# A change to a kernel

A Trainium2 kernel in raw Bass. Each change is traced through the code before it is run; then its result is given, and at the end why.

## The inputs

From the reference program:

~~~python
kernel_name = 'mk_xattn_ffn_d1_seqx_r8_38d9ca'
~~~

The reference program's inputs, by name, type and shape:

~~~text
x: float32 [8, 256, 256]
ctx_2048: float32 [8, 1601, 256]
L0_xattn_W_fc: float32 [256, 256]
L0_xattn_b_fc: float32 [256]
L0_xattn_W_q: float32 [256, 256]
L0_xattn_b_q: float32 [256]
L0_xattn_W_k: float32 [256, 256]
L0_xattn_b_k: float32 [256]
L0_xattn_W_v: float32 [256, 256, 1, 1]
L0_xattn_b_v: float32 [256]
L0_ffn_gate_w: float32 [256, 8]
L0_ffn_base_gate_up: float32 [256, 1024]
L0_ffn_base_down: float32 [512, 256]
L0_ffn_expert_gate_up: float32 [8, 256, 1024]
L0_ffn_expert_down: float32 [8, 512, 256]
~~~

## The kernel

This version passes the check below. Parts that the changes do not touch are left out, as marked.

~~~python
from contextlib import ExitStack
import concourse.bass as bass
from concourse import mybir
F32 = mybir.dt.float32
F32R = mybir.dt.float32r
I32 = mybir.dt.int32
U32 = mybir.dt.uint32
ALU = mybir.AluOpType
ACT = mybir.ActivationFunctionType
AX = mybir.AxisListType
P = 128
B = 8
# ... lines 13 to 17 left out
DH = D // H
PAIRS = H // 2
EPS = 1e-5
QT = NQ // P
KT = -(-NK // P)
GROUPS = 4
GP = PAIRS // GROUPS
GQ = 2 * GP * QT
PHASES = B * GROUPS
VS = DH + 1
GV = 2 * GP * VS
VW = GV + 32 - VS
CHUNKS = [(0, 384, 0), (384, 384, 0), (768, 384, 0), (1151, 450, 1)]
CW = max(w for _, w, _ in CHUNKS)
# ... lines 32 to 34 left out
SCORES = len(RANGES) * GQ
BANKS = 3
def key_rows(kt):
    return min(P, NK - kt * P)
def chunk_tiles(c):
    last = KT if c == len(CHUNKS) - 1 else 3 * c + 3
    return [(kt, kt * P - CHUNKS[c][0], key_rows(kt)) for kt in range(3 * c, last)]
STEP = [
    ["p 0", "0 xturn 0", "p 1"],
# ... lines 44 to 61 stand in the diff
        row = []
        for text in step:
            words = text.split()
            g = int(words.pop(0)) if words[0].isdigit() else None
            kind, arg = words[0], int(words[1]) if len(words) > 1 else 0
            if kind == "S":
                kind, arg = ("S1", n) if n < SCORES else ("S2", n - SCORES)
                n += 1
            row.append((g, kind, arg))
        items.append(row)
    assert n == SCORES + AHEAD, n
    return items
ITEMS = phase_items()
NO_BANK = ("chi", "fhi", "xchi", "V", "prev", "accout")
def active(b, g, kind):
    p = GROUPS * b + g
    if kind in ("f", "chi", "fhi"):
# ... lines 79 to 85 stand in the diff
    if kind[0] == "x":
        return b + 1 < B
    if kind in ("out", "prev", "accout"):
        return p > 0
    return True
def items_of(b, g, s):
    return [(kind, arg) for at, kind, arg in ITEMS[s] if at in (None, g) and active(b, g, kind)]
PRE = [("chi", 0, 0), ("f", 0, 0), ("f", 0, 1), ("xturn", 0, 0), ("xturn", 0, 1), ("xchi", 0, 0), ("chi", 1, 0),
       ("fhi", 0, 0), ("xfc", 0, 0), ("f", 1, 0), ("f", 1, 1), ("chi", 2, 0), ("xp", 0, 0),
       ("p", 0, 0), ("p", 0, 1), ("v", 0, 0), ("v", 0, 1), ("fhi", 1, 0), ("xres", 0, 0),
       ("f", 2, 0), ("f", 2, 1), ("chi", 3, 0), ("p", 1, 0), ("p", 1, 1), ("v", 1, 0), ("v", 1, 1), ("fhi", 2, 0),
       ("f", 3, 0), ("f", 3, 1), ("chi", 4, 0), ("p", 2, 0), ("p", 2, 1), ("v", 2, 0), ("v", 2, 1), ("fhi", 3, 0)]
PRE += [("f", 4, 0), ("S", 0, 0), ("f", 4, 1), ("chi", 5, 0), ("S", 0, 1), ("p", 3, 0), ("S", 0, 2), ("p", 3, 1),
        ("S", 0, 3), ("v", 3, 0), ("S", 0, 4), ("v", 3, 1), ("fhi", 4, 0), ("S", 0, 5), ("S", 0, 6), ("S", 0, 7)]
# ... lines 100 to 106 stand in the diff
        self.n, self.later, self.bank = n, later, n % BANKS
    def count(self, value, each):
        return value if self.later is None else value + each * self.later
    def full(self):
        return self.count(self.n + 1, UNITS)
    def out(self):
        return self.count(self.n // BANKS + 1, UNITS // BANKS)
    def free(self):
        return self.count(self.n // BANKS, UNITS // BANKS)
PRE_AT = {u: n for n, u in enumerate([u for u in PRE if u[0] not in NO_BANK])}
PRE_UNITS = len(PRE_AT)
BODY_AT, AT_END = {}, PRE_UNITS
for _b in range(B):
    for _g in range(GROUPS):
        for _s in range(KT):
            for _kind, _arg in items_of(_b, _g, _s):
                if _kind not in NO_BANK:
# ... lines 124 to 130 stand in the diff
    return Unit(PRE_AT[u])
def body_unit(b, at, g, kind, arg):
    n = BODY_AT[at, g, kind, arg]
    return Unit(n) if isinstance(b, int) else Unit(n, b - at)
def layer_statistics(dve, t, x, count, a, b):
    for i in range(a, b):
        op = dve.bn_stats(t.stats[:, i, :], x[:, i - a, :])
        count(op, i == b - 1)
    for i in range(a, b):
        op = dve.bn_aggr(t.mv[:, i, :], t.stats[:, i, :])
        count(op, i == b - 1)
def attention(nc, t, x, ctx_t, x1, gate_up, down, w_at, slot_x, sums):
# ... lines 143 to 145 left out
    with ExitStack() as ctx:
        def sb(name, shape, dt):
            return ctx.enter_context(nc.sbuf_tensor(name, shape, dt))
        def sem(name):
            return ctx.enter_context(nc.semaphore(name))
        raw = t.raw
        chi = sb("chi", [P, KC, CW], F32R)
        clo = sb("clo", [P, KC, CW], F32R)
        fc = sb("fc", [P, KC, CW], F32)
        fhi = sb("fhi", [P, KC, CW], F32R)
# ... lines 156 to 163 left out
        xparts = sb("xparts", [P, 2, KC, NQ], F32R)
        resx = sb("resx", [P, QT, D], F32)
        res = sb("res", [P, QT, D], F32)
        prob = t.prob
        accsb = sb("accsb", [P, NQ], F32)
# ... lines 169 to 176 stand in the diff
        acc = ctx.enter_context(nc.psum_tensor("acc", [P, 512], F32))
        side = [ctx.enter_context(nc.psum_tensor(f"side{i}", [P, 512], F32)) for i in range(BANKS)]
        side_full = sem("side_full")
        side_free = [sem(f"side_free{i}") for i in range(BANKS)]
        raw_in, xin_in = t.raw_in, t.xin_in
# ... lines 182 to 186 left out
        parts_out = sem("parts_out")
        v_out = sem("v_out")
        first_in = [sem(f"first_in{c}") for c in range(len(CHUNKS))]
        kst_in = [sem(f"kst_in{g}") for g in range(GROUPS)]
        qst_in = [sem(f"qst_in{g}") for g in range(GROUPS)]
# ... lines 192 to 197 stand in the diff
        acc_out = sem("acc_out")
        rec_done = sem("rec_done")
        x1_ready = sem("x1_ready")
        x1_out = sem("x1_out")
        res_in = sem("res_in")
# ... lines 203 to 221 left out
        ones_done = sem("ones_done")
# ... lines 223 to 229 left out
        def after(eng, s, value):
            if known(value):
                eng.wait_ge(s, value)
        def unit_full(eng, u):
            eng.wait_ge(side_full, u.full())
        def unit_out(eng, u):
            eng.wait_ge(side_free[u.bank], u.out())
        def bank_free(eng, u):
            after(eng, side_free[u.bank], u.free())
        def pe_turn_x(pe, u, b, k):
            pe.wait_ge(xn_done, QT * b + QT)
            bank_free(pe, u)
            for q in range(QT):
                mm = pe.transpose(side[u.bank][:, q * P:(q + 1) * P], xn[:, q, k * P:(k + 1) * P], t.ident[:, :])
            mm.then_inc(side_full, 1)
        def pe_fc_x(pe, u, b):
            pe.wait_ge(xlo_done, b + 1)
            bank_free(pe, u)
            for m in range(KC):
                i = 0
                for k in range(KC):
                    for wt, mov in ((t.whi, xhi), (t.whi, xlo), (t.wlo, xhi)):
                        mm = pe.matmul(side[u.bank][:, m * NQ:(m + 1) * NQ], wt[:, 0, k, m * P:(m + 1) * P],
                                       mov[:, k, :], start=(i == 0), stop=(i == 3 * KC - 1))
                        i += 1
            mm.then_inc(side_full, 1)
        def pe_proj_x(pe, u, u_fc):
            unit_out(pe, u_fc)
            bank_free(pe, u)
            for m in range(KC):
                for k in range(KC):
                    mm = pe.matmul(side[u.bank][:, m * NQ:(m + 1) * NQ], t.wq[:, k, m * P:(m + 1) * P], xfc[:, k, :],
                                   start=(k == 0), stop=(k == KC - 1))
            mm.then_inc(side_full, 1)
        def pe_resid_x(pe, u):
            bank_free(pe, u)
            for q in range(QT):
                for k in range(KC):
                    mm = pe.transpose(side[u.bank][:, q * D + k * P:q * D + (k + 1) * P],
                                      xfc[:, k, q * P:(q + 1) * P], t.ident[:, :])
            mm.then_inc(side_full, 1)
        def pe_half(pe, u, c, m, wi, hi, lo):
            bank_free(pe, u)
            w = CHUNKS[c][1]
            i = 0
            for k in range(KC):
                for wt, mov in ((t.whi, hi), (t.whi, lo), (t.wlo, hi)):
                    mm = pe.matmul(side[u.bank][:, 0:w], wt[:, wi, k, m * P:(m + 1) * P], mov[:, k, 0:w],
                                   start=(i == 0), stop=(i == 3 * KC - 1))
                    i += 1
            mm.then_inc(side_full, 1)
        def pe_fc(pe, u, q, c, m):
            pe.wait_ge(lo_c, q + 1)
            pe_half(pe, u, c, m, 0, chi, clo)
        def pe_proj(pe, u, q, c, m):
            pe.wait_ge(lo_f, q + 1)
            pe_half(pe, u, c, m, 1, fhi, flo)
        def pe_val(pe, u, q, c, i):
            pe.wait_ge(lo_f, q + 1)
            bank_free(pe, u)
            for j, (_, o, rows) in enumerate(chunk_tiles(c)[2 * i:2 * i + 2]):
                n = 0
                for k in range(KC):
                    for a, wt in ((fhi, t.whi), (fhi, t.wlo), (flo, t.whi)):
                        mm = pe.matmul(side[u.bank][0:rows, j * D:(j + 1) * D], a[:, k, o:o + rows], wt[:, 2, k, :],
                                       start=(n == 0), stop=(n == 3 * KC - 1))
                        n += 1
            mm.then_inc(side_full, 1)
        def pe_stack_in(pe, b, g):
            pe.wait_ge(kst_in[g], 48 * (b if g < 2 else b + 1))
            pe.wait_ge(qst_in[g], 96 * (b + 1))
        def pe_score(pe, u, g, n):
            bank_free(pe, u)
            r, hq = divmod(n, GQ)
            o, w = RANGES[r]
# ... lines 305 to 314 stand in the diff
            for q in range(QT):
                mm = pe.transpose(side[u.bank][:, q * P:(q + 1) * P], accsb[:, q * P:(q + 1) * P], t.ident[:, :])
# ... lines 317 to 323 stand in the diff
                mm = pe.matmul(into[0:rows, i * 2 * NQ:(i + 1) * 2 * NQ],
                               t.kst[0:97, GP * g + i, s * P:s * P + rows],
                               t.qst[0:97, GP * g + i, :], start=True, stop=True)
            mm.then_inc(st_full, 1)
        def pe_values(pe, p, b, g, kt):
            rows = key_rows(kt)
            pe.wait_ge(exp_done, KT * p + kt + 1)
            if kt == 0:
                pe.wait_ge(v_in[g], 32 * (b + 1))
                after(pe, acc_out, p)
# ... lines 334 to 337 left out
        def act_exp(act, p, g, s):
            rows = key_rows(s)
            act.wait_ge(st_full, KT * p + s + 1)
            after(act, pv_done, KT * (p - 1) + s + 1)
            act.activation(prob[0:rows, s, :], st[(KT * g + s) % 2][0:rows, :], ACT.Exp,
                           scale=float(DH) ** -0.5).then_inc(exp_done, 1)
        def act_turned_x(act, u, b, k):
            unit_full(act, u)
            after(act, xlo_done, b)
            act.activation(xr[:, k, :], side[u.bank][:, 0:NQ], ACT.Copy).then_inc(side_free[u.bank], 1)
        def act_high_x(act, u_turn):
            for u in u_turn:
                unit_out(act, u)
            act.activation(xhi[:, :, :], xr[:, :, :], ACT.Copy).then_inc(xhi_done, 1)
        def act_fc_x(act, u):
            unit_full(act, u)
            for m in range(KC):
                op = act.activation(xfc[:, m, :], side[u.bank][:, m * NQ:(m + 1) * NQ], ACT.Relu,
                                    bias=t.bias[:, 0, m:m + 1])
            op.then_inc(side_free[u.bank], 1)
        def act_proj_x(act, u, b):
            unit_full(act, u)
            after(act, q_out, 16 * b)
            for m in range(KC):
                op = act.activation(xparts[:, 0, m, :], side[u.bank][:, m * NQ:(m + 1) * NQ], ACT.Identity,
                                    bias=t.bias[:, 1, m:m + 1])
            op.then_inc(xphi_done, 1)
        def act_chunk_high(act, q, c):
            w = CHUNKS[c][1]
            act.wait_ge(raw_in, 16 * (q + 1))
            act.activation(chi[:, :, 0:w], raw[:, :, 0:w], ACT.Copy).then_inc(hi_c, 1)
        def act_fc(act, u, q, c, m):
            w = CHUNKS[c][1]
            unit_full(act, u)
            after(act, lo_f, q)
            act.activation(fc[:, m, 0:w], side[u.bank][:, 0:w], ACT.Relu, bias=t.bias[:, 0, m:m + 1])\
               .then_inc(side_free[u.bank], 1)
        def act_fc_high(act, u_fc, c):
            w = CHUNKS[c][1]
            for u in u_fc:
                unit_out(act, u)
            act.activation(fhi[:, :, 0:w], fc[:, :, 0:w], ACT.Copy).then_inc(hi_f, 1)
        def act_proj(act, u, q, c, m):
            w = CHUNKS[c][1]
            unit_full(act, u)
            after(act, parts_out, 32 * q)
            act.activation(parts[:, 0, m, 0:w], side[u.bank][:, 0:w], ACT.Identity, bias=t.bias[:, 2, m:m + 1])\
               .then_inc(phi_done, 1)
        def act_val(act, u, b, c, i):
            tiles = chunk_tiles(c)[2 * i:2 * i + 2]
            unit_full(act, u)
            after(act, v_out, 16 * (VALUE_STORES * b + 2 * c))
            same = len(tiles) == 2 and tiles[1][2] == P
            for j, k in [(0, 2)] if same else [(j, 1) for j in range(len(tiles))]:
                rows = tiles[j][2]
                dst = vst[0:rows, 2 * i + j:2 * i + j + k, :].rearrange("p k (h s) -> p k h s", s=VS)
# ... lines 394 to 404 stand in the diff
                mean, rstd = t.mv[:, bass.ds(QT * b + q, 1), 0], t.rstd[:, bass.ds(QT * b + q, 1)]
                dve.tensor_scalar(xn[:, q, :], xin[:, q, :], mean, rstd, ALU.subtract, ALU.mult).then_inc(xn_done, 1)
        def dve_proj_x(dve, u, b):
            dve.wait_ge(xphi_done, b + 1)
            for m in range(KC):
                op = dve.scalar_tensor_tensor(xparts[:, 1, m, :], in0=side[u.bank][:, m * NQ:(m + 1) * NQ],
                                              scalar=t.bias[:, 1, m:m + 1], in1=xparts[:, 0, m, :].bitcast(F32),
                                              op0=ALU.add, op1=ALU.subtract)
            op.then_inc(side_free[u.bank], 1)
        def dve_resid_x(dve, u, b):
            unit_full(dve, u)
            after(dve, res_in, b)
            dve.tensor_tensor(resx[:, :, :], side[u.bank][:, :].rearrange("p (q d) -> p q d", q=QT), xin[:, :, :],
                              ALU.add).then_inc(side_free[u.bank], 1)
        def dve_proj(dve, u, q, c, m):
            w = CHUNKS[c][1]
            dve.wait_ge(phi_done, KC * q + m + 1)
            dve.scalar_tensor_tensor(parts[:, 1, m, 0:w], in0=side[u.bank][:, 0:w], scalar=t.bias[:, 2, m:m + 1],
                                     in1=parts[:, 0, m, 0:w].bitcast(F32), op0=ALU.add, op1=ALU.subtract)\
               .then_inc(side_free[u.bank], 1)
        def dve_score(dve, u, p, n):
            r, hq = divmod(n, GQ)
            if n == 0:
                after(dve, mx_done, p - 1)
            unit_full(dve, u)
            dve.tensor_reduce(mx[:, p % 2, hq, r:r + 1], side[u.bank][:, 0:RANGES[r][1]], AX.X, ALU.max)\
               .then_inc(side_free[u.bank], 1)
# ... lines 432 to 438 stand in the diff
            dve.tensor_copy(accsb[:, :], acc[:, 0:NQ]).then_inc(acc_out, 1)
        def dve_out(dve, u, p, b, g):
            unit_full(dve, u)
            o = side[u.bank][:, 0:NQ].rearrange("p (q j s) -> p q j s", q=QT, s=32)
            dve.reciprocal(rec[:, :, :], o[:, :, :, DH]).then_inc(rec_done, 1)
            dve.wait_ge(rec_done, p + 1)
            dve.tensor_tensor(att, o[:, :, :, 0:DH], rec[:, :, :].unsqueeze(3).broadcast_to([P, QT, 4, DH]),
                              ALU.mult).then_inc(side_free[u.bank], 1)
            unit_out(dve, u)
# ... lines 448 to 451 left out
        def pool_chunk_low(pool, q, c):
            w = CHUNKS[c][1]
            pool.wait_ge(hi_c, q + 1)
            pool.tensor_tensor(clo[:, :, 0:w], raw[:, :, 0:w], chi[:, :, 0:w].bitcast(F32), ALU.subtract)\
                .then_inc(lo_c, 1)
        def pool_fc_low(pool, q, c):
            w = CHUNKS[c][1]
            pool.wait_ge(hi_f, q + 1)
            pool.tensor_tensor(flo[:, :, 0:w], fc[:, :, 0:w], fhi[:, :, 0:w].bitcast(F32), ALU.subtract)\
# ... lines 461 to 465 left out
        def pool_residual(pool, b, u_resid):
            after(pool, x1_out, 16 * b)
            unit_out(pool, u_resid)
# ... lines 469 to 483 left out
        def sp_load_piece(sp, p):
            e, i = weight_piece(p)
            after(sp, piece_out, 32 * p)
# ... lines 487 to 496 left out
        def sp_load_x(sp, b, u_resid):
            unit_out(sp, u_resid)
# ... lines 499 to 504 left out
        def sp_store_keys(sp, u, b, c, m):
            o, w, lead = CHUNKS[c]
            unit_out(sp, u)
            sp.dma_start(parts_at[b][:, m * P:(m + 1) * P, o + lead:o + w].rearrange("q p n -> p q n"),
                         parts[:, :, m, lead:w].bitcast(F32)).then_inc(parts_out, 16)
        def sp_store_queries(sp, u, b):
            unit_out(sp, u)
            sp.dma_start(q_at[b].rearrange("q (k p) n -> p (q k) n", p=P),
                         xparts[:, :, :, :].rearrange("p q k n -> p (q k) n").bitcast(F32)).then_inc(q_out, 16)
        def sp_store_values(sp, u_val, b, c):
            tiles = chunk_tiles(c)
            unit_out(sp, u_val[0])
            sp.dma_start(v_at[b][:, tiles[0][0]:tiles[0][0] + 2, :], vst[:, 0:2, :]).then_inc(v_out, 16)
            unit_out(sp, u_val[1])
# ... lines 519 to 522 left out
        def sp_load_queries(sp, b, g):
            if g == 0:
                sp.wait_ge(q_out, 16 * (b + 1))
            pairs = slice(GP * g, GP * g + GP)
            for i, part in enumerate((0, 0, 1)):
                for j in range(2):
                    r = 16 * j
                    sp.dma_start(t.qst[32 * i + r:32 * i + r + 16, pairs, j * NQ:(j + 1) * NQ].bitcast(F32),
                                 rows_of(q_at, b, part)[r:r + 16, pairs, :]).then_inc(qst_in[g], 16)
        def sp_load_keys(sp, b, g, o, end, s):
            pairs = slice(GP * g, GP * g + GP)
# ... lines 534 to 539 left out
            sp_load_keys(sp, b, g, 0, NK, kst_in[g])
            sp_load_queries(sp, b, g)
        def sp_load_values(sp, b, g):
            if g == 0:
                sp.wait_ge(v_out, 16 * VALUE_STORES * (b + 1))
            cols = slice(GV * g, GV * (g + 1))
# ... lines 546 to 555 stand in the diff
        def behind(b, g, n):
            return (b + (g + n) // GROUPS, (g + n) % GROUPS)
        def before(b, g):
            return (b, g - 1) if g else (b - 1, GROUPS - 1)
        def batches(eng, body):
            for b in range(B):
                body(b, b)
        def resid_unit(b, at):
            if at == 0:
                return before_unit(("xres", 0, 0))
            return body_unit(b - 1, at - 1, 1, "xres", 0) if isinstance(b, int) else                 Unit(BODY_AT[1, 1, "xres", 0] - UNITS, b - 1)
        def last_scores(units):
            return list({u.bank: u for u in units}.values())
        def pre_scores(p):
            return last_scores([before_unit(u) for u in PRE if u[0] == "S" and u[1] == p])
        def body_scores(b, at, g):
            return last_scores([body_unit(b, at, g, "S1", n) for n in range(AHEAD, SCORES)])
        with nc.Block() as block:
            @block.sync
            def _(sp):
# ... lines 576 to 583 left out
                sp.wait_ge(ones_done, 1)
                sp.dma_start(t.kst[96:97, :, :].rearrange("p a n -> p (a n)").bitcast(F32), t.ones).then_inc(ones_in, 16)
# ... lines 586 to 588 left out
                sp_store_queries(sp, before_unit(("xp", 0, 0)), 0)
                sp.wait_ge(zero_done, 1)
                sp.wait_ge(set_done, 5)
                for q in range(FIRST_CHUNKS):
                    b, c = divmod(q, len(CHUNKS))
                    for m in range(KC):
                        sp_store_keys(sp, before_unit(("p", q, m)), b, c, m)
                    sp_store_values(sp, [before_unit(("v", q, i)) for i in range(2)], b, c)
# ... lines 597 to 599 left out
                        o, w, lead = CHUNKS[c]
                        sp.wait_ge(parts_out, 32 * (q + 1))
                        for g in range(2):
                            sp_load_keys(sp, 0, g, o + lead, o + w, first_in[c])
                    if q in (0, 2):
                        sp_load_queries(sp, 0, q // 2)
# ... lines 606 to 612 stand in the diff
                        new_batch = behind(b, g, 2)[1] == 0
                        if last + 2 < PHASES and not new_batch:
                            sp_load_group(sp, *behind(b, g, 2))
                        if last + 1 < PHASES:
                            sp_load_values(sp, *behind(b, g, 1))
                        if 0 < p - WEIGHTS_FROM <= WEIGHT_PIECES:
                            sp_store_piece(sp, p - WEIGHTS_FROM - 1)
                        if g == 2 and at + 2 < B:
                            sp_load_x(sp, b + 2, body_unit(b, at, 1, "xres", 0))
                        if active(at, g, "p"):
                            cb, c = behind(b, g, 5)
                            for m in range(KC):
                                sp_store_keys(sp, body_unit(b, at, g, "p", m), cb, c, m)
                        if last + 2 < PHASES and new_batch:
                            sp_load_group(sp, *behind(b, g, 2))
                        if active(at, g, "v"):
                            cb, c = behind(b, g, 5)
                            sp_store_values(sp, [body_unit(b, at, g, "v", i) for i in range(2)], cb, c)
                        if 0 <= p - WEIGHTS_FROM < WEIGHT_PIECES:
                            sp_load_piece(sp, p - WEIGHTS_FROM)
                        if last + 7 < PHASES:
                            sp_load_chunk(sp, p + 7, *behind(b, g, 7))
                        if g == 0 and at > 0:
                            sp_store(sp, b - 1)
# ... lines 637 to 643 stand in the diff
                sp.wait_ge(empty_out, 16 * (SLOT_PARTS + 1))
                sp.wait_ge(x1_out, 16 * B)
            @block.gpsimd
            def _(pool):
                pool.memset(t.ident[:, :], 0.0).then_inc(set_done, 1)
                pool.memset(t.half[:, :], -0.5).then_inc(set_done, 1)
                pool.wait_ge(set_done, 2)
                pool.affine_select(out=t.ident[:, :], in_=t.ident[:, :], compare_op=ALU.not_equal, fill=1.0,
# ... lines 652 to 670 left out
                def body(b, at):
                    for g in range(GROUPS):
                        p = GROUPS * b + g
                        c = behind(b, g, 6)[1]
                        if active(at, g, "chi"):
# ... lines 676 to 678 left out
                        if active(at, g, "fhi"):
# ... lines 680 to 688 left out
            def _(act):
# ... lines 690 to 694 left out
                for kind, q, arg in PRE:
                    b, c = divmod(q, len(CHUNKS))
                    if kind == "xturn":
                        act_turned_x(act, before_unit((kind, q, arg)), 0, arg)
                    elif kind == "xchi":
                        act_high_x(act, [before_unit(("xturn", 0, k)) for k in range(KC)])
                    elif kind == "xfc":
                        act_fc_x(act, before_unit((kind, q, arg)))
                    elif kind == "xp":
                        act_proj_x(act, before_unit((kind, q, arg)), 0)
                    elif kind == "chi":
                        act_chunk_high(act, q, c)
                        if q == 0:
                            for i in range(3):
                                act.wait_ge(w_in[i], 16)
                                act.activation(t.whi[:, i, :, :], t.wraw[:, i, :, :], ACT.Copy).then_inc(w_hi_done, 1)
                            act.wait_ge(small_in, 16 * (len(t.bias_in) + 2))
                    elif kind == "f":
                        act_fc(act, before_unit((kind, q, arg)), q, c, arg)
                    elif kind == "fhi":
                        act_fc_high(act, [before_unit(("f", q, m)) for m in range(KC)], c)
                    elif kind == "p":
# ... lines 717 to 724 stand in the diff
                        p = GROUPS * b + g
                        for s in range(KT):
                            act_exp(act, p, g, s)
                            for kind, arg in items_of(at, g, s):
                                if kind == "xchi":
                                    act_high_x(act, [body_unit(b, at, g, "xturn", k) for k in range(KC)])
                                elif kind == "chi":
                                    act_chunk_high(act, p + 6, behind(b, g, 6)[1])
                                elif kind == "fhi":
                                    act_fc_high(act, [body_unit(b, at, g, "f", m) for m in range(KC)],
                                                behind(b, g, 6)[1])
                                elif kind == "xturn":
                                    act_turned_x(act, body_unit(b, at, g, kind, arg), b + 1, arg)
                                elif kind == "xfc":
                                    act_fc_x(act, body_unit(b, at, g, kind, arg))
                                elif kind == "xp":
                                    act_proj_x(act, body_unit(b, at, g, kind, arg), b + 1)
                                elif kind == "f":
                                    act_fc(act, body_unit(b, at, g, kind, arg), p + 6, behind(b, g, 6)[1], arg)
                                elif kind == "p":
# ... lines 745 to 756 stand in the diff
                    def step(op, wait):
                        done[0] += 1
                        op.then_inc(s, 1)
                        if wait:
                            dve.wait_ge(s, done[0])
                    return step
                dve.wait_ge(xin_in, 16)
                layer_statistics(dve, t, xin, count(first_stats), 0, QT)
# ... lines 765 to 772 left out
                layer_statistics(dve, t, t.xrest, count(rest_stats), QT, B * QT)
                dve.tensor_scalar(t.vare[:, QT:], t.mv[:, QT:, 1], EPS, None, ALU.add).then_inc(rest_var, 1)
                for kind, q, arg in PRE:
                    if kind == "xp":
                        dve_proj_x(dve, before_unit((kind, q, arg)), 0)
                    elif kind == "xres":
                        dve_resid_x(dve, before_unit((kind, q, arg)), 0)
                    elif kind == "p":
                        dve_proj(dve, before_unit((kind, q, arg)), q, q % len(CHUNKS), arg)
                    elif kind == "S":
                        dve_score(dve, before_unit((kind, q, arg)), q, arg)
# ... lines 784 to 786 left out
                def body(b, at):
                    for g in range(GROUPS):
# ... lines 789 to 791 left out
                        for s in range(KT):
                            for kind, arg in items_of(at, g, s):
                                if kind == "xp":
                                    dve_proj_x(dve, body_unit(b, at, g, kind, arg), b + 1)
                                elif kind == "xres":
                                    dve_resid_x(dve, body_unit(b, at, g, kind, arg), b + 1)
                                elif kind == "p":
                                    dve_proj(dve, body_unit(b, at, g, kind, arg), p + 5, behind(b, g, 5)[1], arg)
                                elif kind in ("S1", "S2"):
                                    dve_score(dve, body_unit(b, at, g, kind, arg), p + int(kind[1]), arg)
                                    if arg == SCORES - 1:
                                        dve_max(dve, body_scores(b, at, g), p + 1)
                                elif kind == "accout":
                                    dve_acc_out(dve, p - 1)
                                elif kind == "out":
                                    dve_out(dve, body_unit(b, at, g, kind, arg), p - 1, *before(b, g))
# ... lines 808 to 811 left out
            def _(pe):
                for kind, q, arg in PRE:
                    c = q % len(CHUNKS)
                    if kind == "xturn":
                        pe.wait_ge(set_done, 3)
                        pe_turn_x(pe, before_unit((kind, q, arg)), 0, arg)
                    elif kind == "xfc":
                        pe_fc_x(pe, before_unit((kind, q, arg)), 0)
                    elif kind == "xp":
                        pe_proj_x(pe, before_unit((kind, q, arg)), before_unit(("xfc", 0, 0)))
                    elif kind == "xres":
                        pe_resid_x(pe, before_unit((kind, q, arg)))
                    elif kind == "f":
                        if q == 0:
                            pe.wait_ge(w_lo_done, 1)
                        pe_fc(pe, before_unit((kind, q, arg)), q, c, arg)
                    elif kind == "p":
                        if q == 0:
                            pe.wait_ge(w_lo_done, 3)
                        pe_proj(pe, before_unit((kind, q, arg)), q, c, arg)
                    elif kind == "v":
                        pe_val(pe, before_unit((kind, q, arg)), q, c, arg)
                    elif kind == "S":
                        if arg == 0:
                            pe.wait_ge(qst_in[q], 96)
                        if q == 0 and arg == 0:
                            pe.wait_ge(first_in[0], 96)
# ... lines 839 to 846 stand in the diff
                    for g in range(GROUPS):
                        p = GROUPS * b + g
                        for s in range(KT):
                            pe_transposed_scores(pe, p, g, s)
                            for kind, arg in items_of(at, g, s):
                                if kind == "V":
                                    pe_values(pe, p, b, g, arg)
                                elif kind == "prev":
                                    pe_values(pe, p - 1, *before(b, g), arg)
                                elif kind == "xturn":
                                    pe_turn_x(pe, body_unit(b, at, g, kind, arg), b + 1, arg)
                                elif kind == "xfc":
                                    pe_fc_x(pe, body_unit(b, at, g, kind, arg), b + 1)
                                elif kind == "xp":
                                    pe_proj_x(pe, body_unit(b, at, g, kind, arg), body_unit(b, at, 0, "xfc", 0))
                                elif kind == "xres":
                                    pe_resid_x(pe, body_unit(b, at, g, kind, arg))
                                elif kind == "f":
                                    pe_fc(pe, body_unit(b, at, g, kind, arg), p + 6, behind(b, g, 6)[1], arg)
                                elif kind == "p":
                                    pe_proj(pe, body_unit(b, at, g, kind, arg), p + 5, behind(b, g, 5)[1], arg)
                                elif kind == "v":
                                    pe_val(pe, body_unit(b, at, g, kind, arg), p + 5, behind(b, g, 5)[1], arg)
                                elif kind in ("S1", "S2"):
                                    ahead = behind(b, g, 1 if kind == "S1" else 2)
# ... lines 872 to 879 stand in the diff
                for kt in range(8, KT):
                    pe_values(pe, PHASES - 1, B - 1, GROUPS - 1, kt)
                pe_out(pe, Unit(AT_END), PHASES - 1)
I = 512
E = 8
# ... lines 885 to 910 left out
def ffn(nc, ident, x1, w_at, slot_x, acc, gate_w, out):
    with ExitStack() as ctx:
        def sb(name, shape, dt=F32):
            return ctx.enter_context(nc.sbuf_tensor(name, shape, dt))
        def sem(name):
            return ctx.enter_context(nc.semaphore(name))
        def bank(name):
            return ctx.enter_context(nc.psum_tensor(name, [P, 512], F32))
# ... lines 919 to 928 left out
        count = sb("count", [P, E])
# ... lines 930 to 940 left out
        with ExitStack() as lent:
            def lend(name, shape, dt=F32):
                return lent.enter_context(nc.sbuf_tensor(name, shape, dt))
# ... lines 944 to 964 left out
        below, ones = [ranking[:, 2 + i, 0:P] for i in range(2)]
# ... lines 966 to 977 left out
        pg = [bank(f"pg{i}") for i in range(2)]
        pu = [bank(f"pu{i}") for i in range(2)]
        py = [bank(f"py{i}") for i in range(4)]
# ... lines 981 to 1033 left out
        def after(eng, s, value):
            if value > 0:
                eng.wait_ge(s, value)
# ... lines 1037 to 1040 left out
        def shared_product(eng, c, f):
# ... lines 1042 to 1047 left out
            after(eng, hl_done, n - 1)
# ... lines 1049 to 1064 left out
        with nc.Block() as block:
            @block.sync
            def _(sp):
# ... lines 1068 to 1079 left out
                def load_rows(n):
                    after(sp, yg_out, 16 * (n - XG + 1))
# ... lines 1082 to 1097 left out
            def _(pool):
                pool.memset(half[:, :], -0.5).then_inc(consts, 1)
                pool.memset(ones, 1.0).then_inc(consts, 1)
                pool.wait_ge(consts, 2)
                pool.affine_select(out=below, in_=ones, compare_op=ALU.is_gt, fill=0.0,
# ... lines 1103 to 1125 left out
                for k in range(TOP):
                    after(pool, rows_out, 16 * T * k)
# ... lines 1128 to 1134 left out
                for n in range(SLOT_TILES):
                    pool.wait_ge(yg_done, n + 1)
                    after(pool, yg_out, 16 * n)
# ... lines 1138 to 1142 left out
            def _(dve):
# ... lines 1144 to 1183 left out
                link(dve.tensor_reduce(top[:, :], logits, AX.X, ALU.max))
                dve.tensor_tensor(ex[:, :, :], logits, by_token(top), ALU.subtract).then_inc(sub_done, 1)
                dve.wait_ge(gate_exp, 1)
                link(dve.tensor_reduce(top[:, :], ex[:, :, :], AX.X, ALU.add))
# ... lines 1188 to 1196 left out
                link(dve.tensor_reduce(rank[:, :, :], beats[:, :, :, :].rearrange("p t a b -> p t b a"), AX.X,
# ... lines 1198 to 1201 left out
                link(dve.tensor_reduce(top[:, :], comb[:, :, :], AX.X, ALU.add))
# ... lines 1203 to 1215 left out
                link(dve.tensor_copy(count[:, :], upto[:, T - 1, :]))
                link(dve.tensor_tensor(pick[:, :, :], count[:, :].unsqueeze(1).broadcast_to([P, T, E]),
                                       iota16[:, :].unsqueeze(2).broadcast_to([P, T, E]), ALU.is_gt))
                link(dve.tensor_reduce(tiles[0][:, :], pick[:, :, :].rearrange("p t e -> p e t"), AX.X, ALU.add))
# ... lines 1220 to 1228 left out
                link(dve.tensor_reduce(expert_f[:, :], ends[:, :, :], AX.X, ALU.add))
# ... lines 1230 to 1238 left out
                for k in range(TOP):
                    for src, dst in ((slot, slot_f), (comb, weight)):
                        link(dve.scalar_tensor_tensor(pick[:, :, :], in0=rank[:, :, :], scalar=float(k + 1),
                                                      in1=src[:, :, :], op0=ALU.is_equal, op1=ALU.mult))
                        link(dve.tensor_reduce(dst[:, :, k], pick[:, :, :], AX.X, ALU.add))
# ... lines 1244 to 1265 left out
                def product(n):
                    dve.wait_ge(sg_done, n + 1)
                    dve.wait_ge(up_full, n + 1)
                    after(dve, hg_turned, n)
                    dve.tensor_tensor(hg[:, :], sg[:, :], pu[0][:, :], ALU.mult).then_inc(hg_done, 1)
                def scaled(n):
                    dve.wait_ge(yg_full, n + 1)
                    after(dve, yg_out, 16 * (n - YG + 1))
# ... lines 1274 to 1287 left out
            def _(act):
                def high_rows(c):
                    for i in range(c * TQ, (c + 1) * TQ):
                        act.wait_ge(turned, i + 1)
                        act.activation(xh[:, :, i * P:(i + 1) * P],
                                       turn[i % 4][:, 0:D].rearrange("p (k q) -> p k q", k=KC), ACT.Copy)\
                           .then_inc(xh_done, 1)
                def copy_logits(c):
                    act.wait_ge(logit_full, c + 1)
                    act.activation(lt[c][:, :], py[2 + c % 2][0:E, :], ACT.Copy).then_inc(lt_done, 1)
                act.wait_ge(gw_in, 16)
                act.activation(gwh[:, :, :], gw[:, :, :], ACT.Copy).then_inc(gwh_done, 1)
# ... lines 1300 to 1306 left out
                def shared_high(c, f):
                    n = FT * c + f
                    act.wait_ge(mul_done, n + 1)
                    after(act, y_full, TQ * c)
                    act.activation(hh[:, f, :], hf[f % 2][:, :], ACT.Copy).then_inc(hh_done, 1)
                def copy_y(c):
                    for q in range(TQ):
                        i = TQ * c + q
                        act.wait_ge(y_full, i + 1)
                        after(act, y_done, i - 1)
                        act.activation(y_copy[q % 2], py[q % 2][:, 0:D], ACT.Copy).then_inc(y_copied, 1)
                for c in range(TC):
                    for f in range(FT):
                        n = FT * c + f
                        act.wait_ge(g_full, n + 1)
                        after(act, mul_done, n - 1)
                        act.activation(sil[f % 2][:, :], pg[f % 2][:, :], ACT.Silu).then_inc(sil_done, 1)
                        if c < POOL_TC:
                            act.activation(up_copy[f % 2][:, :], pu[f % 2][:, :], ACT.Copy).then_inc(up_copied, 1)
# ... lines 1326 to 1330 left out
                def turn_x(n):
                    act.wait_ge(xg_turned, n + 1)
                    after(act, up_full, n - 1)
                    act.activation(xgh[n % 2][:, :, :], py[0][:, 0:D].rearrange("p (k q) -> p k q", k=KC), ACT.Copy)\
                       .then_inc(xgh_done, 1)
                def turn_h(n):
                    act.wait_ge(hg_turned, n + 1)
                    after(act, yg_full, n)
                    act.activation(hgh[:, :, :], pu[1][:, :].rearrange("p (f q) -> p f q", f=FT), ACT.Copy)\
# ... lines 1340 to 1344 left out
                for n in range(SLOT_TILES):
                    act.wait_ge(gate_full, n + 1)
                    after(act, hg_done, n)
# ... lines 1348 to 1354 left out
            def _(pe):
                def turn_rows(c):
                    for i in range(c * TQ, (c + 1) * TQ):
                        pe.wait_ge(n_done, i + 1)
                        after(pe, xl_done, i - 3)
                        for k in range(KC):
                            mm = pe.transpose(turn[i % 4][:, k * P:(k + 1) * P], rows[:, i, k * P:(k + 1) * P],
                                              ident[:, :])
                        mm.then_inc(turned, 1)
                def logits(c):
                    pe.wait_ge(xl_done, TQ * (c + 1))
                    after(pe, lt_done, c - 1)
# ... lines 1367 to 1382 left out
                for i in range(T):
                    mm = pe.transpose(py[2][:, i * E:(i + 1) * E], lt[i // TQ][:, i % TQ * P:(i % TQ + 1) * P],
                                      ident[0:E, 0:E])
                mm.then_inc(lt_turned, 1)
                def gate_up(c, f):
                    n = FT * c + f
                    after(pe, mul_done, n - 1)
# ... lines 1390 to 1398 left out
                def counts():
# ... lines 1400 to 1403 left out
                    pe.matmul(py[3][:, T * E:2 * T * E], ones, sel_all, start=True, stop=True)\
                      .then_inc(count_full, 1)
                def down(c):
                    pe.wait_ge(hl_done, FT * (c + 1))
                    for q in range(TQ):
                        n = TQ * c + q
                        after(pe, y_done, n - 1)
# ... lines 1411 to 1428 left out
                def turn_x(n):
                    pe.wait_ge(xg_in[n % XG], 16 * (n // XG + 1))
                    after(pe, xgl_done, n)
                    for k in range(KC):
                        mm = pe.transpose(py[0][:, k * P:(k + 1) * P], xg[:, n % XG, k * P:(k + 1) * P], ident[:, :])
                    mm.then_inc(xg_turned, 1)
                def turn_h(n):
                    pe.wait_ge(hg_done, n + 1)
                    after(pe, hgl_done, n)
                    for f in range(FT):
                        mm = pe.transpose(pu[1][:, f * P:(f + 1) * P], hg[:, f * P:(f + 1) * P], ident[:, :])
# ... lines 1440 to 1456 left out
                def down_half(n, w):
                    pe.wait_ge(hgl_done, n + 1)
                    after(pe, yg_done, n)
# ... lines 1460 to 1473 left out
                for n in range(SLOT_TILES):
                    pe.wait_ge(xgl_done, n + 1)
                    after(pe, sg_done, n - 1)
# ... lines 1477 to 1483 left out
                    after(pe, hg_done, n)
# ... lines 1485 to 1494 left out
def attend(nc, x, ctx_t, w_fc, b_fc, w_q, b_q, w_k, b_k, w_v, b_v, x1, ident, gate_up, down, w_at, slot_x, acc):
    with ExitStack() as ctx:
        def sb(name, shape, dt):
            return ctx.enter_context(nc.sbuf_tensor(name, shape, dt))
        t = Kept()
        t.kst = sb("kst", [P, PAIRS, NK], F32R)
        t.qst = sb("qst", [P, PAIRS, 2 * NQ], F32R)
# ... lines 1502 to 1512 left out
        t.ident = ident
# ... lines 1514 to 1523 left out
        t.ones = lent[0:PAIRS, o + 3 * KC * D:o + 3 * KC * D + NK]
# ... lines 1525 to 1529 left out
def program(nc, x, ctx_t, w_fc, b_fc, w_q, b_q, w_k, b_k, w_v, b_v, gate_w, gate_up, down, out):
# ... lines 1531 to 1534 left out
    with nc.sbuf_tensor("ident", [P, P], F32) as ident:
        attend(nc, x, ctx_t, w_fc, b_fc, w_q, b_q, w_k, b_k, w_v, b_v, x1, ident, gate_up, down, w_at, slot_x, acc)
        ffn(nc, ident, x1, w_at, slot_x, acc, gate_w, out)
# ... lines 1538 to 1560 left out
~~~

## The check

Each version is built for the chip and then run in the instruction-level simulator with its race detector on. The run must end, and the outputs must be finite and agree with the reference within bounds. A version can fail by a data race, a semaphore race, a deadlock, NaN or inf, wrong values, a read of memory that it has not written, or a refusal by the build. The simulator fills memory that was never written with NaN and refuses most reads of bytes that still belong to an earlier tile.

## Change 1, to the kernel above

~~~diff
--- before.py
+++ after.py
@@ -44,18 +44,18 @@
     ["S", "v 0", "S", "0 xturn 1"],
     ["S"],
     ["S", "S", "v 1", "S", "chi", "S"],
-    ["S", "S", "prev 8", "prev 9", "prev 10", "prev 11", "prev 12", "accout", "S", "0 xchi"],
+    ["S", "S", "prev 8", "prev 9", "prev 10", "prev 11", "prev 12", "accout", "max", "S", "0 xchi"],
     ["S", "S", "f 0", "S", "S"],
     ["S", "f 1", "S", "S"],
     ["fhi", "S", "out", "V 0", "V 1", "S"],
     ["S", "S", "0 xfc"],
     ["S", "S"],
-    ["1 xp", "S", "1 xres", "V 2", "V 3", "V 4", "V 5", "tm", "S"],
+    ["1 xp", "S", "1 xres", "V 2", "V 3", "V 4", "V 5", "max", "S"],
     ["S", "S"],
     ["S", "S", "V 6", "V 7", "S", "S", "S"],
 ]
 ORDER = [x for step in STEP for x in step]
-AHEAD = ORDER[ORDER.index("tm"):].count("S")
+AHEAD = ORDER[ORDER.index("max"):].count("S")
 def phase_items():
     items, n = [], AHEAD
     for step in STEP:
@@ -79,7 +79,7 @@
         return p + 6 < PHASES
     if kind in ("p", "v"):
         return p + 5 < PHASES
-    if kind in ("S1", "tm"):
+    if kind in ("S1", "max"):
         return p + 1 < PHASES
     if kind == "S2":
         return p + 2 < PHASES
@@ -100,7 +100,7 @@
 PRE += [("f", 5, 0), ("S", 0, 8), ("f", 5, 1), ("S", 0, 9), ("p", 4, 0), ("S", 0, 10), ("p", 4, 1), ("S", 0, 11),
         ("v", 4, 0), ("S", 0, 12), ("v", 4, 1), ("fhi", 5, 0), ("S", 0, 13), ("S", 0, 14), ("S", 0, 15)]
 PRE += [("S", 1, n) for n in range(AHEAD - 3)] + [("S", 0, n) for n in range(2 * GQ, SCORES)]
-PRE += [("S", 1, AHEAD - 3), ("S", 1, AHEAD - 2), ("tm", 0, 0), ("S", 1, AHEAD - 1)]
+PRE += [("S", 1, n) for n in range(AHEAD - 3, AHEAD)]
 FIRST_CHUNKS = 5
 class Unit:
     def __init__(self, n, later=None):
@@ -124,7 +124,6 @@
                     BODY_AT[_b, _g, _kind, _arg] = AT_END
                     AT_END += 1
 UNITS = BODY_AT[2, 0, "p", 0] - BODY_AT[1, 0, "p", 0]
-assert UNITS % BANKS == 0, UNITS
 LOOP_TO = 6
 assert all(BODY_AT[b, 0, "p", 0] == BODY_AT[1, 0, "p", 0] + UNITS * (b - 1) for b in range(2, LOOP_TO + 1))
 def before_unit(u):
@@ -169,8 +168,8 @@
         att = accsb[:, 0:P].rearrange("p (q j d) -> p q j d", q=QT, d=DH)
         rec = sb("rec", [P, QT, 4], F32)
         mx = sb("mx", [P, 2, GQ, len(RANGES)], F32)
-        mxr = sb("mxr", [P, GQ], F32)
-        mrow = sb("mrow", [GQ, P], F32R)
+        mxr = sb("mxr", [P, 32], F32R)
+        mrow = sb("mrow", [P, 32], F32)
         piece = sb("piece", [P, PIECE], F32)
         piece_hi = sb("piece_hi", [P, PIECE], F32R)
         st = [ctx.enter_context(nc.psum_tensor(f"st{i}", [P, 4 * NQ], F32)) for i in range(2)]
@@ -192,6 +191,7 @@
         v_in = [sem(f"v_in{g}") for g in range(GROUPS)]
         row_in = sem("row_in")
         mx_done = sem("mx_done")
+        mx_turned = sem("mx_turned")
         st_full = sem("st_full")
         exp_done = sem("exp_done")
         pv_done = sem("pv_done")
@@ -305,10 +305,6 @@
             pair, col = GP * g + hq // 4, hq % 4
             pe.matmul(side[u.bank][:, 0:w], t.qst[0:96, pair, col * P:(col + 1) * P], t.kst[0:96, pair, o:o + w],
                       start=True, stop=True).then_inc(side_full, 1)
-        def pe_turn_max(pe, u, p):
-            pe.wait_ge(mx_done, p + 1)
-            bank_free(pe, u)
-            pe.transpose(side[u.bank][0:GQ, 0:P], mxr[:, :], t.ident[:, :]).then_inc(side_full, 1)
         def pe_out(pe, u, p):
             pe.wait_ge(acc_out, p + 1)
             bank_free(pe, u)
@@ -317,7 +313,7 @@
             mm.then_inc(side_full, 1)
         def pe_transposed_scores(pe, p, g, s):
             if s == 0:
-                pe.wait_ge(row_in, 16 * (p + 1))
+                pe.wait_ge(row_in, 64 * (p + 1))
             after(pe, exp_done, KT * p + s - 1)
             rows, into = key_rows(s), st[(KT * g + s) % 2]
             for i in range(GP):
@@ -394,11 +390,6 @@
                 op = act.activation(dst[:, :, :, 0:DH], side[u.bank][0:rows, j * D:(j + k) * D]
                                     .rearrange("p (k h s) -> p k h s", k=k, s=DH), ACT.Copy)
             op.then_inc(side_free[u.bank], 1)
-        def act_max_row(act, u, p):
-            unit_full(act, u)
-            after(act, row_in, 16 * p)
-            act.activation(mrow[:, :], side[u.bank][0:GQ, 0:P], ACT.Copy, scale=-1.0)\
-               .then_inc(side_free[u.bank], 1)
         def dve_normalise_x(dve, b):
             dve.wait_ge(xin_in, 16 * (b + 1))
             for q in range(QT):
@@ -432,7 +423,10 @@
         def dve_max(dve, u_last, p):
             for u in u_last:
                 unit_out(dve, u)
-            dve.tensor_reduce(mxr[:, :], mx[:, p % 2, :, :], AX.X, ALU.max).then_inc(mx_done, 1)
+            dve.tensor_reduce(mxr[:, 0:GQ], mx[:, p % 2, :, :], AX.X, ALU.max).then_inc(mx_done, 1)
+            dve.wait_ge(mx_done, p + 1)
+            after(dve, row_in, 64 * p)
+            dve.transpose(mrow[:, :], mxr[:, :].bitcast(F32)).then_inc(mx_turned, 1)
         def dve_acc_out(dve, p):
             dve.wait_ge(pv_done, KT * (p + 1))
             after(dve, x1_ready, p)
@@ -546,10 +540,12 @@
             rows = key_rows(KT - 1)
             sp.dma_start(t.v[0:rows, g, KT - 1, 0:GV], v_at[b][0:rows, KT - 1, cols]).then_inc(v_in[g], 16)
             sp.dma_start(t.v[:, g, 0:KT - 1, 0:GV], v_at[b][:, 0:KT - 1, cols]).then_inc(v_in[g], 16)
-        def sp_max_row(sp, u, g):
-            unit_out(sp, u)
-            sp.dma_start(t.qst[96:97, GP * g:GP * (g + 1), :].rearrange("p a n -> p (a n)").bitcast(F32),
-                         mrow[:, :].bitcast(F32)).then_inc(row_in, 16)
+        def sp_max_row(sp, p, g):
+            sp.wait_ge(mx_turned, p + 1)
+            row = t.qst[96:97, GP * g:GP * (g + 1), :].rearrange("p a n -> p (a n)").bitcast(F32)
+            for i in range(P // 32):
+                sp.dma_start(row.rearrange("p (h i c) -> p h i c", i=P // 32, c=32)[:, :, i, :],
+                             mrow[32 * i:32 * i + GQ, :]).then_inc(row_in, 16)
         def sp_store(sp, b):
             sp.wait_ge(x1_ready, GROUPS * (b + 1))
             sp.dma_start(x1[b].rearrange("(t p) d -> p t d", p=P), res[:, :, :]).then_inc(x1_out, 16)
@@ -606,7 +602,7 @@
                     if c == len(CHUNKS) - 1:
                         sp_load_values(sp, 0, 0)
                 sp_load_x(sp, 1, before_unit(("xres", 0, 0)))
-                sp_max_row(sp, before_unit(("tm", 0, 0)), 0)
+                sp_max_row(sp, 0, 0)
                 def body(b, at):
                     for g in range(GROUPS):
                         p, last = GROUPS * b + g, GROUPS * at + g
@@ -637,7 +633,7 @@
                         if g == 1 and at + 1 < B:
                             sp_store_queries(sp, body_unit(b, at, g, "xp", 0), b + 1)
                         if last + 1 < PHASES:
-                            sp_max_row(sp, body_unit(b, at, g, "tm", 0), behind(b, g, 1)[1])
+                            sp_max_row(sp, p + 1, behind(b, g, 1)[1])
                 batches(sp, body)
                 sp_store(sp, B - 1)
                 sp.wait_ge(piece_out, 32 * WEIGHT_PIECES)
@@ -717,8 +713,6 @@
                         act_proj(act, before_unit((kind, q, arg)), q, c, arg)
                     elif kind == "v":
                         act_val(act, before_unit((kind, q, arg)), b, c, arg)
-                    elif kind == "tm":
-                        act_max_row(act, before_unit((kind, q, arg)), 0)
                 act.wait_ge(rest_var, 1)
                 def body(b, at):
                     for g in range(GROUPS):
@@ -745,12 +739,11 @@
                                     act_proj(act, body_unit(b, at, g, kind, arg), p + 5, behind(b, g, 5)[1], arg)
                                 elif kind == "v":
                                     act_val(act, body_unit(b, at, g, kind, arg), *behind(b, g, 5), arg)
-                                elif kind == "tm":
-                                    act_max_row(act, body_unit(b, at, g, kind, arg), p + 1)
                 batches(act, body)
             @block.vector
             def _(dve):
-                dve.memset(t.ones, 1.0).then_inc(ones_done, 1)
+                dve.memset(t.ones, -1.0).then_inc(ones_done, 1)
+                dve.memset(mxr[:, :].bitcast(F32), 0.0).then_inc(ones_done, 1)
                 dve.memset(t.qst[0:96, :, :].bitcast(F32), 0.0).then_inc(zero_done, 1)
                 def count(s):
                     done = [0]
@@ -839,8 +832,6 @@
                         if q == 0 and arg % GQ == 0 and arg // GQ + 1 < len(CHUNKS):
                             pe.wait_ge(first_in[arg // GQ + 1], 96)
                         pe_score(pe, before_unit((kind, q, arg)), q, arg)
-                    elif kind == "tm":
-                        pe_turn_max(pe, before_unit((kind, q, arg)), 0)
                 pe.wait_ge(ones_in, 16)
                 pe.wait_ge(set_done, 5)
                 def body(b, at):
@@ -872,8 +863,6 @@
                                     if kind == "S2" and arg == 0:
                                         pe_stack_in(pe, *ahead)
                                     pe_score(pe, body_unit(b, at, g, kind, arg), ahead[1], arg)
-                                elif kind == "tm":
-                                    pe_turn_max(pe, body_unit(b, at, g, kind, arg), p + 1)
                                 elif kind == "out":
                                     pe_out(pe, body_unit(b, at, g, kind, arg), p - 1)
                 batches(pe, body)
~~~

### Trace

1. The hunks in order:
 - STEP gains "max" in step 4 and replaces "tm" with "max" in step 10. AHEAD is counted from the first "max".
 - `active` tests "max" instead of "tm".
 - PRE loses its "tm" entry, and its S runs depend on AHEAD.
 - The assert on `UNITS % BANKS` goes.
 - `mxr` becomes [P, 32] F32R and `mrow` becomes [P, 32] F32. `mx_turned` is new.
 - `pe_turn_max` and `act_max_row` go, and the row_in unit becomes 64.
 - `dve_max` adds two waits and a transpose.
 - `sp_max_row` issues four DMAs.
 - The ones row becomes -1.0, and mxr is zeroed.
 - The "tm" branches in ACT and PE go.

2. AHEAD. S counts per step from step 1 are 2, 1, 4, 3, 4, 3, 2, 2, 2, 2, 2, 5, total 32. `first_in[arg // GQ + 1]` with four chunks, and `SCORES = len(RANGES) * GQ`, fit GQ = 8 and SCORES = 32. `ORDER.index("max")` now finds step 4. The S entries after it number 1+4+3+2+2+2+2+2+5 = 23. The old value after "tm" was 1+2+5 = 8. `phase_items` starts at n = 23, ends at 55, and `assert n == SCORES + AHEAD` holds. S1 covers 23..31, exactly the nine S before the first "max", so dve_max still follows n = 31.

3. The prelude with AHEAD = 23. After S(0,15) it runs S(1,0..19), then S(0,16..31), then S(1,20..22). Are the keys for S(1,16..19) waited for? The PE waits `first_in[arg // GQ + 1]` only beside `q == 0`. S(0,0) waits chunks 0 and 1, and S(0,8) waits chunk 2. Chunk 3 is waited at S(0,16), now after S(1,19). `qst_in[1]` is fed by the load issued at q = 2, before chunk 3's keys. If range 2 reaches past column 1151, the read of `t.kst` is unordered with chunk 3's load. The lines of RANGES are left out, so this is possible and not proved.

4. The new row path. With QT = 2 and GP = 2, `mx` reduces to [128, 8] in `mxr[:, 0:GQ]`; columns 8..31 come from the new memset. The wait `mx_done >= p + 1` separates the reduce from the transpose. The Trainium skill gives VectorE a transpose of independent 32x32 blocks. So block i puts head row h at mrow partition 32i+h with 32 queries. `sp_max_row` reads `mrow[32 * i:32 * i + GQ, :]` into columns h*128 + 32i + c, a total of 4*8*32 = 1024 elements, equal to GP*2*NQ. The placement is right.

5. Sign and counts. The old row was -max times ones; the new one is +max times -1.0, the same product. Each row now makes four increments of 16. Phase 0 waits for 64 and the last for 64*32 = 2048, which fits four DMAs per phase. The DVE rewrite for p = 1 waits `row_in >= 64`, so mrow is not overwritten under a DMA. The wait for mx_turned is p+1, one increment per phase. This path closes.

6. mxr reuse. dve_max(p+1) overwrites mxr after transpose(p) on the same queue, with many waited instructions between. `sp.wait_ge(ones_done, 1)` still covers the ones memset, the first of the two increments. No visible error follows there.

7. Removed bank users. "tm" was a unit: PE filled it with `side_full` and ACT released it with `side_free`. Both disappear. What numbers does "max" now receive? `NO_BANK = ("chi", "fhi", "xchi", "V", "prev", "accout")` is unchanged and does not contain "max". The enumeration takes every active item with `if _kind not in NO_BANK` and does `BODY_AT[_b, _g, _kind, _arg] = AT_END; AT_END += 1`. So each "max" receives a unit number, and a phase holds two; the second overwrites the first key but still advances AT_END. For phase 0, `p + 1 < PHASES` holds, so both count.

8. Does any engine service that unit? The PE's printed branches are V, prev, xturn, xfc, xp, xres, f, p, v, S1/S2 and out; no "max", so nothing adds to `side_full`. DVE calls dve_max from S1 arg 31, not from "max", and that increments only `mx_done` and `mx_turned`. ACT's printed branches have none either.

9. Follow phase 0, step 4. Let m be the first "max" number. Units 0..m-1 bring `side_full` to m. The next S in step 4 (S2, n = 0) is unit m+1, and step 5 starts with unit m+2. The PE can issue m+1 and m+2 once their older bank users are released, bringing `side_full` to m+2. Unit m+3, the next S, uses bank m % 3. `bank_free` waits `side_free[m % 3] >= (m+3)//3`, which is m//3 + 1. The releases possible before it are only those of units below m in that bank, m//3 in number. The missing release belongs to unit m, and nobody makes it.

10. Can DVE help? dve_score for m+1 waits `side_full >= m+2`, met after the PE fills m+2. Its release goes to bank (m+1) % 3. For m+2 it waits `side_full >= m+3`, which needs unit m+3 from the PE. The PE waits on bank m % 3, whose later releases all need later units. Both stand still for ever, and ACT and SP then stall behind them.

11. The removed assert. `batches` calls `body(b, b)` with integers, so `Unit(n)` has no `later` and UNITS // BANKS is unused. Four "tm" per batch leave and eight "max" enter, so UNITS is no longer a multiple of 3, harmless here. The remaining assert on BODY_AT compares equal batches and holds.

12. Weighing. The prelude order of S(1,16..19) is a possible data race that rests on the unseen RANGES. The uncounted "max" units stop PE and DVE in the first body phase on every schedule. The forecast is a hang: the side-bank semaphores never reach the value the PE waits for.

Verdict before the run: it deadlocks (chance of passing: 3 in 100).

### Result

The version failed with a data race.

~~~text
RaceCondition: Single-core race (core 0)
READ(kst) without proper synchronization with prior op WRITE(kst) that updates first_in3 to 64, but this READ only waited on first_in3 >= 0. The prior op is SDMA packets on HWDGE queue of SP (qSPDynamicHW) engines 0,1,2,3,4,5,6,7,8,9,10,11,12,13,14,15 (#64 on engine 0).
Prior Instruction I-147 :  SP DMACopy out=[dt.float32@kst_set+414210:[[12808, 32], [1601, 2], [1, 449]]] in=[dt.float32@parts_at_set+513472:[[1601, 32], [51232, 2], [1, 449]]] queue=qSPDynamicHW mode=Copy oob_is_err=True cce_op=AluOpType.bypass single_packet=False ant_dge_precooked=True  update:S[first_in3]+=16
Current Instruction I-6803 :  PE Matmult wait:S[side_free0]>=23 out=[dt.float32@side0_set:[[512, 128], [1, 400]]] in=[dt.float32r@kst_set+4004:[[12808, 96], [1, 400]], dt.float32r@qst_set+1024:[[4096, 96], [1, 128]]] start_tensor_calc=True stop_tensor_calc=True tile_size=(128, 128) tile_position=(0, 0)  update:S[side_full]++1
~~~

## Trying a fix

Step 3 found it: the Matmult reads pair 2, columns 802 to 1201, as S(1,16), before the `first_in[3]` wait; DMACopy I-147 writes from 1152. The added "max" made AHEAD 23. Repair: one "max", at the old "tm", and, for step 7, "max" in NO_BANK.

~~~diff
--- before.py
+++ after.py
@@ -45,5 +45,5 @@
     ["S"],
     ["S", "S", "v 1", "S", "chi", "S"],
-    ["S", "S", "prev 8", "prev 9", "prev 10", "prev 11", "prev 12", "accout", "max", "S", "0 xchi"],
+    ["S", "S", "prev 8", "prev 9", "prev 10", "prev 11", "prev 12", "accout", "S", "0 xchi"],
     ["S", "S", "f 0", "S", "S"],
     ["S", "f 1", "S", "S"],
@@ -73,5 +73,5 @@
     return items
 ITEMS = phase_items()
-NO_BANK = ("chi", "fhi", "xchi", "V", "prev", "accout")
+NO_BANK = ("chi", "fhi", "xchi", "V", "prev", "accout", "max")
 def active(b, g, kind):
     p = GROUPS * b + g
~~~

AHEAD is 8 again, so the prelude runs S(1,0..4), range 0 only, before S(0,16) waits for chunk 3. "max" takes no unit, so no release is missing. The row path has not yet run to its end: the 32x32 transpose, four increments of 16 per phase, the reuse of `mxr` and the order that the removed "tm" gave. Each is ordered by `mx_done`, `mx_turned` or `row_in`, so a pass is likely. Chance of passing: 85 in 100.

The patched version passed the check.

The pass confirms that the race on `kst` is gone and that the new row path runs to its end; the patched version was not run on a chip. The patch cures the fault. It gives up the "max" of step 4, with the earlier S2 scores it brought. The `NO_BANK` hunk was not tested alone. `UNITS // BANKS` in `Unit` stays inexact, which would matter only if `later` were used.

## Why change 1 failed

The deciding rule, that only the full completion count shows that a DMA's data has landed, is in the Trainium skill's DMA page. Before the change, only S(1,0) to S(1,4), all of range 0, stood ahead of S(0,16), and every later phase 1 score came after its wait for chunk 3. A chip could read stale keys, though whether it would in a given run is a matter of timing.

The trace in hindsight. Step 3 found the pair and then left it "possible and not proved" because RANGES is unseen. The printed lines already pointed to it. The wait `first_in[arg // GQ + 1]` at arg 16 selects chunk 3, which suggests that range 2 needs that chunk. With GQ = 8 and SCORES = 32 there are four ranges over 1151 + 450 = 1601 keys; if they are nearly equal, at about 400 each, range 2 ends near 1200, past 1152.

Step 12 then ranked the hang first, although the early scores stand in the prelude, before any body phase, and the run ended at the race.

The hang of steps 7 to 10 recounts correctly from the printed lines, but no run showed it: the race came first, and the patched version has "max" in `NO_BANK`.

Step 6 closed the reuse of `mxr` on "many waited instructions" without naming one. The chain is `mx_turned`, the row DMAs, `row_in` at the PE's next phase, and then `side_full`, on which the DVE waits before the next reduce.

To carry over. When a derived count such as AHEAD reorders a prelude, check each moved read against the DMA waits that only another phase's items carry. Rank faults by where the program meets them.
